# A change to a kernel

A Trainium2 kernel in raw Bass. Each change is traced through the code before it is run; then its result is given, and at the end why.

## The inputs

From the reference program:

~~~python
kernel_name = 'mk_flamingo_gated_d4_seqx_r8_c74a87'
~~~

The reference program's inputs, by name, type and shape:

~~~text
x: float32 [16, 128, 256]
ctx_2048: float32 [16, 128, 256]
mask_BxS2_bk0: bool [16, 128]
g_xattn: float32 [4]
g_ffn: float32 [4]
L0_xattn_decay: float32 []
L0_xattn_W_in: float32 [256, 256]
L0_xattn_b_in: float32 [256]
L0_xattn_W_out: float32 [256, 256]
L0_xattn_b_out: float32 [256]
L0_xattn_gamma: float32 [256]
L0_xattn_beta: float32 [256]
L0_ffn_weight: float32 [256, 256]
L0_ffn_scale_weight: float32 [256]
L0_ffn_bias: float32 [256]
L1_ffn_router_w: float32 [16, 256]
L1_ffn_w_gate: float32 [16, 256, 176]
L1_ffn_w_up: float32 [16, 256, 176]
L1_ffn_w_down: float32 [16, 176, 256]
L1_ffn_sh_gate: float32 [256, 704]
L1_ffn_sh_up: float32 [256, 704]
L1_ffn_sh_down: float32 [704, 256]
L1_ffn_sh_gate_w: float32 [256, 1]
L2_xattn_Wq: float32 [256, 256]
L2_xattn_Wk: float32 [256, 256]
L2_xattn_Wv: float32 [256, 256]
L2_ffn_wa: float32 [256, 16]
L2_ffn_rg: float32 [16, 256, 128]
L2_ffn_rgb: float32 [16, 128]
L2_ffn_rw1: float32 [16, 256, 128]
L2_ffn_rb1: float32 [16, 128]
L2_ffn_rw2: float32 [16, 128, 256]
L2_ffn_rb2: float32 [16, 256]
L2_ffn_sg: float32 [2, 256, 128]
L2_ffn_sgb: float32 [2, 128]
L2_ffn_sw1: float32 [2, 256, 128]
L2_ffn_sb1: float32 [2, 128]
L2_ffn_sw2: float32 [2, 128, 256]
L2_ffn_sb2: float32 [2, 256]
L3_xattn_gamma: float32 []
L3_ffn_gate_weight: float32 [16, 256]
L3_ffn_expert_bias: float32 [16]
L3_ffn_gate_proj: float32 [16, 128, 256]
L3_ffn_up_proj: float32 [16, 128, 256]
L3_ffn_down_proj: float32 [16, 256, 128]
L3_ffn_shared_gate: float32 [128, 256]
L3_ffn_shared_up: float32 [128, 256]
L3_ffn_shared_down: float32 [256, 128]
~~~

## The kernel

This version passes the check below. Parts that the changes do not touch are left out, as marked.

~~~python
from contextlib import ExitStack
import concourse.bass as bass
from concourse import mybir
F32 = mybir.dt.float32
BF16 = mybir.dt.bfloat16
I32 = mybir.dt.int32
U8 = mybir.dt.uint8
ALU = mybir.AluOpType
ACT = mybir.ActivationFunctionType
AX = mybir.AxisListType
ds = bass.ds
P = 128
NB = 16
D = 256
C = D // P
NE = 16
# ... lines 17 to 27 left out
class Chain:
    def __init__(self, eng, sem, base=0):
        self.eng, self.sem, self.base, self.n = eng, sem, base, 0
    def __call__(self, ins):
        ins.then_inc(self.sem, 1)
        self.n += 1
        self.eng.wait_ge(self.sem, self.base + self.n)
        return ins
def flat(ap):
    return ap.rearrange("p a b -> p (a b)")
class At:
# ... lines 39 to 41 left out
    def count(self, each, plus=0):
        if self.j is None:
            return self.k * each + plus
        return self.j * (2 * each) + (self.k * each + plus)
    def of(self, view):
        view = view[:]
        if self.j is None:
            return view[:, self.k:self.k + 1]
        lo = self.k - self.k % 2
        dims = "abcd"[:len(view.shape) - 2]
        pairs = view[:, lo:lo + 2 * self.steps].rearrange(f"p (j u) {' '.join(dims)} -> p j u {' '.join(dims)}", u=2)
        return pairs[:, ds(self.j, 1), self.k % 2]
def each_batch(eng, body):
    body(None, At(0), At(1))
    with eng.Fori(0, NB // 2 - 1) as j:
        body(At(0, j), At(1, j), At(2, j))
        body(At(1, j), At(2, j), At(3, j))
    body(At(NB - 2), At(NB - 1), None)
# ... lines 60 to 71 left out
def _build(nc, io, top):
    def sb(name, shape, dt=F32, at=None):
        return (at or top).enter_context(nc.sbuf_tensor(name, shape, dt))
    bank = [top.enter_context(nc.psum_tensor(f"bank{i}", [P, 512], F32)) for i in range(8)]
    x = sb("x", [P, NB, D])
    xn = sb("xn", [P, NB, D])
# ... lines 78 to 80 left out
    ident = sb("ident", [P, P])
    ones = sb("ones", [P, P])
    neg_half = sb("neg_half", [P, 64])
    stats = sb("stats", [P, NB, 6])
    var = sb("var", [P, 2, NB])
    nmean = sb("nmean", [P, NB])
    rstd = sb("rstd", [P, NB])
    comb = sb("comb", [P, NB, 20])
    xs = sb("xs", [P, 2, D])
# ... lines 90 to 92 left out
    for k, n in PACKED:
        view = pack[:, at:at + n]
        small[k] = view.rearrange("p (c n) -> p c n", c=C) if k in CHUNKED else view
        at += n
    gbias = sb("gbias", [3, 18 * 256], BF16)
    row_in = sb("row_in", [P, NB, 4], I32)
    row_out = sb("row_out", [P, NB, 4], I32)
# ... lines 100 to 107 stand in the diff
    NCH, CH = 6, 18 * 256 // 6
    bias_raw = sb("bias_raw", [3, CH])
    x_loaded, ctx_loaded, ctxT_loaded, pack_loaded, rest_loaded = (
        top.enter_context(nc.semaphore(n)) for n in ("x_loaded", "ctx_loaded", "ctxT_loaded", "pack_loaded",
# ... lines 112 to 126 left out
    def carver(layer=None):
# ... lines 128 to 130 left out
        def carve(shape):
            n = 1
            for k in shape[1:]:
                n *= k
            view = space[0:shape[0], at[0]:at[0] + n]
            at[0] += n
            assert at[0] <= limit
            if len(shape) > 2:
                names = "abcd"[:len(shape) - 1]
                view = view.rearrange(f"p ({' '.join(names)}) -> p {' '.join(names)}",
                                      **{k: v for k, v in zip(names, shape[1:])})
            return view
        return carve
    def setup():
        with ExitStack() as st:
            sem = lambda n: st.enter_context(nc.semaphore(n))
            cleared = sem("su_cleared")
            block = st.enter_context(nc.Block())
            @block.sync
            def _(sp):
                sp.dma_start(x[:], io["x"]).then_inc(x_loaded, 16)
                sp.dma_start(ctx[:], io["ctx"]).then_inc(ctx_loaded, 16)
                sp.dma_start(ctxT[:], io["ctxT"]).then_inc(ctxT_loaded, 16)
# ... lines 154 to 163 left out
            def _(pool):
                nc.gpsimd.memset(ident[:], 0.0).then_inc(cleared, 1)
                nc.gpsimd.memset(ones[:], 1.0)
                nc.gpsimd.memset(neg_half[:], -0.5)
                pool.iota(numbers_i[:], pattern=[[1, 80]], base=0, channel_multiplier=0).then_inc(cleared, 1)
# ... lines 169 to 177 left out
    def finish_vector(dve, own, var_ready, rstd_ready):
        nc.vector.tensor_tensor(nmean[:], stats[:, :, 1], stats[:, :, 4], ALU.add).then_inc(own, 1)
        nc.vector.tensor_tensor(var[:, 0, :], stats[:, :, 1], stats[:, :, 4], ALU.subtract).then_inc(own, 1)
        nc.vector.tensor_tensor(var[:, 1, :], stats[:, :, 2], stats[:, :, 5], ALU.add).then_inc(own, 1)
        dve.wait_ge(own, 3)
        nc.vector.tensor_tensor(var[:, 0, :], var[:, 0, :], var[:, 0, :], ALU.mult).then_inc(own, 1)
        nc.vector.tensor_scalar(var[:, 1, :], var[:, 1, :], 1.0 / D, LN_EPS, ALU.mult, ALU.add).then_inc(own, 1)
        nc.vector.tensor_scalar(nmean[:], nmean[:], -0.5, None, ALU.mult).then_inc(own, 1)
        dve.wait_ge(own, 6)
# ... lines 187 to 189 left out
    def finish_pool(pool, var_ready, rstd_ready):
        pool.wait_ge(var_ready, 1)
        nc.gpsimd.tensor_tensor(rstd[:], var[:, 1, :], neg_half[:, 0:NB], ALU.pow).then_inc(rstd_ready, 1)
    def norm_tile(out, src, t):
        return nc.vector.tensor_scalar(out, t.of(src).rearrange("p a d -> p (a d)"),
                                       t.of(nmean[:]), t.of(rstd[:]), ALU.add, ALU.mult)
    def decay_attention():
        with ExitStack() as st:
            sem = lambda n: st.enter_context(nc.semaphore(f"l0a_{n}"))
# ... lines 199 to 205 stand in the diff
            cw = sb("cw", [P, 2], F32, st)
            bb = sb("bb", [P, C], F32, st)
            sumT = sb("sumT", [P, C, NB], F32, st)
            inT = sb("inT", [P, C, NB], F32, st)
            gg = sb("l0b_gg", [P, 2, D], F32, st)
            tmp = sb("l0b_tmp", [P, 2, D], F32, st)
# ... lines 212 to 217 left out
            def _(dve):
                step = Chain(dve, own)
# ... lines 220 to 227 left out
                with dve.Fori(0, NB) as t:
                    nc.vector.tensor_scalar(xn[:, ds(t, 1), :], x[:, ds(t, 1), :], nmean[:, ds(t, 1)],
                                            rstd[:, ds(t, 1)], ALU.add, ALU.mult).then_inc(based, 1)
                step(nc.vector.tensor_scalar(gg[:, 0, :], small["l0_gamma"], tg_x[:, 0:1], None, ALU.mult))
                nc.vector.tensor_scalar(gg[:, 1, :], small["l0_beta"], tg_x[:, 0:1], None, ALU.mult).then_inc(based, 1)
# ... lines 233 to 240 left out
                dve.wait_ge(based, NB)
                for b in range(NB):
                    dve.wait_ge(pe_done, 3 + b)
                    nc.vector.tensor_tensor(xn[:, b, :], xn[:, b, :], bank[2 + b % 4][:, 0:D], ALU.add).then_inc(summed, 1)
                    if b:
                        dve.wait_ge(summed, b)
                        nc.vector.bn_stats(stats[:, b - 1, :], xn[:, b - 1, :])
                dve.wait_ge(summed, NB)
# ... lines 249 to 263 stand in the diff
                pool.wait_ge(based, NB + 1)
                with pool.Fori(0, NB) as t:
                    nc.gpsimd.tensor_tensor(flat(x[:, ds(t, 1), :]), flat(x[:, ds(t, 1), :]), gg[:, 1, :],
                                            ALU.add).then_inc(based, 1)
                finish_pool(pool, *fin[1][1:])
            @block.tensor
            def _(pe):
                pe.wait_ge(cw_ready, 1)
                pe.wait_ge(ctx_loaded, 16)
                nc.tensor.matmul(bank[0][:, 32:33], ones[:], cw[:, 0:1], start=True, stop=True)
# ... lines 274 to 294 left out
    def linear():
        with ExitStack() as st:
            sem = lambda n: st.enter_context(nc.semaphore(f"l0f_{n}"))
            normed, turned, xT_ready, y_ready, own, added, w_ready, *fin = (
                sem(n) for n in ("normed", "turned", "xT", "y", "own", "added", "w", "fin", "var", "rstd"))
# ... lines 300 to 306 left out
            def _(pe):
                def turn(t):
# ... lines 309 to 312 left out
                    last.then_inc(turned, 1)
                def body(prev, t, nxt, far):
                    if prev is None:
                        turn(t)
                        pe.wait_ge(w_ready, 4)
                    if nxt:
                        turn(nxt)
                    pe.wait_ge(xT_ready, t.count(1, 1))
                    if prev:
                        pe.wait_ge(added, t.count(1, 0))
                    for c in range(C):
                        nc.tensor.matmul(bank[2 + t.u][:, 0:D], xT[:, t.u, c, :], w[:, c, :], start=(c == 0),
                                         stop=False)
                    nc.tensor.matmul(bank[2 + t.u][:, 0:D], ones[0:1, :], small["l0_bias"][0:1, :], start=False,
                                     stop=True).then_inc(y_ready, 1)
                each_batch_far(pe, body)
            @block.scalar
            def _(act):
                def body(prev, t, nxt, far):
                    act.wait_ge(turned, t.count(1, 1))
                    nc.scalar.copy(flat(xT[:, t.u]), bank[t.u][:, 0:D]).then_inc(xT_ready, 1)
                each_batch_far(act, body)
            @block.vector
            def _(dve):
# ... lines 337 to 342 left out
                dve.sem_inc(added, 1)
                def body(prev, t, nxt, far):
                    if prev is None:
                        norm_tile(xs[:, 0, :], x, t).then_inc(normed, 1)
                        norm_tile(xs[:, 1, :], x, nxt).then_inc(normed, 1)
                    if far:
                        dve.wait_ge(turned, t.count(1, 1))
                        norm_tile(xs[:, far.u, :], x, far).then_inc(normed, 1)
                    xt = flat(t.of(x))
                    dve.wait_ge(y_ready, t.count(1, 1))
                    nc.vector.tensor_tensor(xt, xt, bank[2 + t.u][:, 0:D], ALU.add).then_inc(added, 1)
                    dve.wait_ge(added, t.count(1, 2))
                    nc.vector.bn_stats(flat(t.of(stats)), xt)
                each_batch_far(dve, body)
    def masked_attention():
        with ExitStack() as st:
            sem = lambda n: st.enter_context(nc.semaphore(f"l1a_{n}"))
            (normed, turned, xT_ready, s_ready, shift_ready, exp_ready, e_turned, eT_ready, y_ready, own,
             added, *fin) = (sem(n) for n in ("normed", "turned", "xT", "s", "shift", "exp", "et", "eT", "y", "own",
# ... lines 362 to 365 left out
            total = sb("total", [P, 2], F32, st)
# ... lines 367 to 372 left out
            zeroed = sem("zeroed")
            @block.sync
            def _(sp):
                rows = slots_in.rearrange("(t p) d -> p t d", p=P)
                for t in range(0, 80, NB):
                    sp.dma_start(rows[:, t:t + NB, :], xn[:]).then_inc(zeroed, 16)
                sp.wait_ge(zeroed, 16 * 80 // NB)
# ... lines 380 to 383 left out
            def _(pe):
                pe.wait_ge(ctxT_loaded, 16)
                def scores(b):
# ... lines 387 to 390 left out
                    last.then_inc(turned, 1)
# ... lines 392 to 396 left out
                def body(prev, b, nxt, far):
                    if prev is None:
                        scores(b)
                    if nxt:
                        scores(nxt)
                    pe.wait_ge(exp_ready, b.count(1, 1))
                    nc.tensor.transpose(bank[4 + b.u][:, 0:P], e[:, b.u, :], ident[:]).then_inc(e_turned, 1)
                    pe.wait_ge(eT_ready, b.count(1, 1))
                    nc.tensor.matmul(bank[6 + b.u][:, 0:D], eT[:, b.u, :], flat(b.of(ctx)), start=True,
                                     stop=True).then_inc(y_ready, 1)
                each_batch_far(pe, body)
            @block.scalar
            def _(act):
                def copy(b):
                    act.wait_ge(turned, b.count(1, 1))
                    nc.scalar.copy(flat(xT[:, b.u]), bank[b.u][:, 0:D]).then_inc(xT_ready, 1)
                def body(prev, b, nxt, far):
                    if prev is None:
                        copy(b)
                    if nxt:
                        copy(nxt)
                    act.wait_ge(shift_ready, b.count(1, 1))
                    nc.scalar.activation(e[:, b.u, :], score[:, b.u, :], ACT.Exp, bias=shift[:, b.u:b.u + 1],
                                         accum_out=total[:, b.u:b.u + 1]).then_inc(exp_ready, 1)
                each_batch_far(act, body)
            @block.vector
            def _(dve):
# ... lines 424 to 439 left out
                def body(prev, b, nxt, far):
                    if prev is None:
                        norm_tile(xs[:, b.u, :], x, b).then_inc(normed, 1)
# ... lines 443 to 463 left out
    def many_heads():
        H, HD, W = 32, 8, 8 * 9
        carve = carver()
        with ExitStack() as st:
            sem = lambda n: st.enter_context(nc.semaphore(f"l2a_{n}"))
# ... lines 469 to 519 left out
                def body(prev, b, nxt, far):
                    if prev is None:
                        roots(b, None)
                        roots(nxt, None)
                    if far:
                        roots(far, b.count(1, 1))
                each_batch_far(pool, body)
            @block.tensor
            def _(pe):
                def turn(b):
# ... lines 530 to 557 left out
                def body(prev, b, nxt, far):
# ... lines 559 to 564 left out
                    for n in range(8 + 1):
                        if n < 8:
                            c, g = divmod(n, 4)
                            rows = slice(32 * g, 32 * g + 32)
# ... lines 569 to 673 left out
                def body(prev, b, nxt, far):
                    if prev is None:
                        norm(b)
                        norm(nxt)
                        sums(b)
                        scale(b)
                        sums(nxt)
                        spread(b)
                    if far:
                        dve.wait_ge(turned, b.count(1, 1))
                        norm(far)
                    if nxt:
                        scale(nxt)
                    if prev:
                        finish(prev)
                    if far:
                        sums(far)
                    if nxt:
                        spread(nxt)
                    if nxt is None:
                        finish(b)
                each_batch_far(dve, body)
    def channel_heads():
        H, HD, L = 8, 16, D
        scale = HD ** -0.5
        G, N = 4, 8
        carve = carver()
        with ExitStack() as st:
            sem = lambda n: st.enter_context(nc.semaphore(f"l3a_{n}"))
# ... lines 703 to 712 left out
            total = carve([P, 2, 2, H])
# ... lines 714 to 749 left out
                def body(prev, b, nxt):
                    if prev is None:
                        prep(b, None)
                    if nxt:
                        prep(nxt, prev and prev.count(N, N))
                each_batch(pool, body)
            @block.tensor
            def _(pe):
                def scores(b, n):
                    qh, g = divmod(n, G)
                    rows = slice(32 * g, 32 * g + 32)
# ... lines 761 to 767 left out
                def turn(b, n):
# ... lines 769 to 793 left out
                def body(prev, b, nxt):
                    for n in range(N):
                        scores(b, n)
                        if n >= 2:
                            turn(b, n - 2)
                        elif prev:
                            turn(prev, N - 2 + n)
                        if n >= 3:
                            values(b, n - 3)
                        elif prev:
                            values(prev, N - 3 + n)
                        if n == 5 and prev:
                            turn_back(prev)
                    if nxt is None:
                        turn(b, N - 2)
                        values(b, N - 3)
                        turn(b, N - 1)
                        values(b, N - 2)
                        values(b, N - 1)
                        turn_back(b)
# ... lines 814 to 816 left out
                def body(prev, b, nxt):
                    for n in range(N):
                        qh, g = divmod(n, G)
                        act.wait_ge(m_ready, b.count(N, n + 1))
                        for j in range(2):
                            nc.scalar.activation(e[n % 4][:, j, :], S[n % 4][:, j * L:(j + 1) * L], ACT.Exp,
                                                 bias=mx[:, n % 4, j:j + 1], scale=-1.0,
                                                 accum_out=total[:, b.u, qh, 2 * g + j:2 * g + j + 1]
                                                 ).then_inc(e_ready, 1)
                each_batch(act, body)
            @block.vector
            def _(dve):
# ... lines 829 to 838 left out
                def divide(b):
# ... lines 840 to 843 left out
                    nc.vector.tensor_copy(o[:].rearrange("p q h d -> p (q h) d"),
                                          tot.unsqueeze(2).broadcast_to([P, 2 * H, HD])).then_inc(o_ready, 1)
                def add(b):
# ... lines 847 to 852 left out
                    nc.vector.tensor_tensor(flat(b.of(x)), flat(b.of(x)), out[:], ALU.add).then_inc(added, 1)
                    dve.wait_ge(added, b.count(1, 1))
                    nc.vector.bn_stats(flat(b.of(stats)), flat(b.of(x)))
                def body(prev, b, nxt):
                    if prev is None:
                        norm_tile(xs[:, b.u, :], x, b).then_inc(normed, 1)
                    for n in range(N):
                        extremes(b, n)
                        if n >= 2:
                            copy(b, n - 2)
                        elif prev:
                            copy(prev, N - 2 + n)
                        if prev and n == 3:
                            divide(prev)
                        if prev and n == 7:
                            add(prev)
                        if nxt and n == 5:
                            norm_tile(xs[:, nxt.u, :], x, nxt).then_inc(normed, 1)
                    if nxt is None:
                        copy(b, N - 2)
                        copy(b, N - 1)
                        divide(b)
                        add(b)
                each_batch(dve, body)
    def route(layer):
        m = MOE[layer]
        R = 17 if layer == 1 else 16
        router = small[f"l{layer}_router"]
        with ExitStack() as st:
            sem = lambda n: nc.alloc_semaphore(f"r{layer}_{n}")
            turned, xT_ready, l_ready, own, act_done, to_act, taken = (
                sem(n) for n in ("turned", "xT", "l", "own", "act", "ta", "taken"))
            carve = carver(layer)
            t = lambda n, s: carve(s)
            lg = t("lg", [P, NB, R])
            prob = t("prob", [P, NB, PAD])
            rep = t("rep", [P, NB, PAD])
# ... lines 890 to 896 stand in the diff
            normed, xn_ready, *fin = (sem(n) for n in ("normed", "xn", "fin", "var", "rstd"))
            sel_ready, counted, comb_ready, c_turned, cT_ready, b_ready, b_added, tri_ready = (
                sem(n) for n in ("sel", "counted", "comb", "ct", "cT", "b", "ba", "tri"))
            if layer == 2:
# ... lines 901 to 903 left out
            def _(pool):
                nc.gpsimd.memset(before[:], 1.0).then_inc(tri_ready, 1)
                pool.wait_ge(tri_ready, 1)
                nc.gpsimd.affine_select(out=before[:], in_=before[:], compare_op=ALU.is_gt, fill=0.0, base=0,
# ... lines 908 to 911 left out
            def _(pe):
                def turn(b):
                    pe.wait_ge(normed, b.count(1, 1))
                    for c in range(C):
                        last = nc.tensor.transpose(bank[b.u][:, c * P:(c + 1) * P], xs[:, b.u, c * P:(c + 1) * P],
                                                   ident[:])
                    last.then_inc(turned, 1)
                def body(prev, b, nxt, far):
                    if prev is None:
                        turn(b)
                    if nxt:
                        turn(nxt)
                    pe.wait_ge(xT_ready, b.count(1, 1))
                    pe.wait_ge(taken, b.count(1, 1))
                    for c in range(C):
                        last = nc.tensor.matmul(bank[2 + b.u][:, 0:R], xT[:, b.u, c, :], router[:, c, :],
                                                start=(c == 0), stop=(c == C - 1))
                    last.then_inc(l_ready, 1)
                each_batch_far(pe, body)
# ... lines 931 to 937 stand in the diff
                    def turn_comb(t):
                        nc.tensor.transpose(bank[4 + t % 2][0:E, 0:P], comb[:, t, 0:E], ident[:]).then_inc(c_turned, 1)
                    turn_comb(0)
# ... lines 941 to 949 left out
            def _(act):
                def body(prev, b, nxt, far):
                    act.wait_ge(turned, b.count(1, 1))
                    nc.scalar.copy(flat(xT[:, b.u]), bank[b.u][:, 0:D]).then_inc(xT_ready, 1)
                each_batch_far(act, body)
                act.wait_ge(to_act, 1)
                if layer == 1:
                    nc.scalar.activation(prob[:, :, 0:NE], prob[:, :, 0:NE], ACT.Exp).then_inc(act_done, 1)
                    nc.scalar.activation(row[:, 2, :], lg[:, :, NE], ACT.Sigmoid).then_inc(act_done, 1)
# ... lines 959 to 965 left out
            def _(dve):
                bc = lambda a, n=NE: a.unsqueeze(2).broadcast_to([P, NB, n])
                nc.vector.memset(prob[:], FILL).then_inc(own, 1)
                nc.vector.memset(best[:], FILL).then_inc(own, 1)
                finish_vector(dve, *fin)
                dve.sem_inc(taken, 2)
                def body(prev, b, nxt, far):
                    if prev is None:
                        norm_tile(xs[:, 0, :], x, b).then_inc(normed, 1)
                        norm_tile(xs[:, 1, :], x, nxt).then_inc(normed, 1)
                    if far:
                        dve.wait_ge(turned, b.count(1, 1))
                        norm_tile(xs[:, far.u, :], x, far).then_inc(normed, 1)
                    norm_tile(flat(b.of(xn)), x, b).then_inc(xn_ready, 1)
                    dve.wait_ge(l_ready, b.count(1, 1))
                    nc.vector.tensor_copy(flat(b.of(lg)), bank[2 + b.u][:, 0:R]).then_inc(taken, 1)
# ... lines 982 to 984 left out
                dve.wait_ge(own, 2)
                step = Chain(dve, own, 2)
                if layer == 1:
                    step(nc.vector.tensor_reduce(row[:, 0, :], lg[:, :, 0:NE], AX.X, ALU.max))
                    nc.vector.tensor_tensor(prob[:, :, 0:NE], lg[:, :, 0:NE], bc(row[:, 0, :]),
                                            ALU.subtract).then_inc(to_act, 1)
# ... lines 991 to 995 left out
                else:
                    dve.sem_inc(to_act, 1)
# ... lines 998 to 1001 left out
                    else:
# ... lines 1003 to 1007 left out
                        lo = t("lo", [P, NB, 4, 2])
# ... lines 1009 to 1035 left out
                for i in range(NB):
                    nc.vector.max(best[:, i, :], prob[:, i, 0:NE]).then_inc(own, 1)
                step.n += NB
                dve.wait_ge(own, 2 + step.n)
                step(nc.vector.memset(best[:, :, m["k"]:8], FILL))
                for i in range(NB):
                    nc.vector.match_replace(rep[:, i, :], best[:, i, :], prob[:, i, :], TAKEN).then_inc(own, 1)
                step.n += NB
                dve.wait_ge(own, 2 + step.n)
                w = comb[:, :, 0:NE]
                step(nc.vector.tensor_scalar(sel[:], rep[:, :, 0:NE], TAKEN, None, ALU.is_equal))
                dve.sem_inc(sel_ready, 1)
# ... lines 1048 to 1058 left out
                n = m["E"] - NE
                if layer == 1:
                    step(nc.vector.tensor_scalar(row[:, 2, :], row[:, 2, :], tg_f[:, 1:2], None, ALU.mult))
                    step(nc.vector.tensor_copy(comb[:, :, NE:NE + n], bc(row[:, 2, :], n)))
                else:
                    step(nc.vector.memset(comb[:, :, NE:NE + n], 1.0))
                    step(nc.vector.tensor_scalar(comb[:, :, NE:NE + n], comb[:, :, NE:NE + n],
                                                 tg_f[:, layer:layer + 1], None, ALU.mult))
                if layer == 2:
                    dve.sem_inc(comb_ready, 1)
                    for b in range(NB):
                        step(nc.vector.scalar_tensor_tensor(x[:, b, :], xn[:, b, :], tg_f[:, 2:3], x[:, b, :],
                                                            ALU.mult, ALU.add))
# ... lines 1072 to 1111 stand in the diff
        step(nc.vector.memset(mine, 0.0))
        for e in range(NE):
            step(nc.vector.scalar_tensor_tensor(mine, numbers[0:1, 0:routed], nt[0:1, 1, e:e + 1], mine, ALU.is_ge,
                                                ALU.add))
        step(nc.vector.tensor_scalar(mine, mine, NE - 1.0, None, ALU.min))
        step(nc.vector.tensor_copy(tile_expert[:, 0:first + routed], tile_expert_f[:, 0:first + routed]))
    def bias_parts(pool, load, part, b_in, own):
        step = Chain(pool, own)
        for i in range(NCH):
# ... lines 1121 to 1124 left out
            step(nc.gpsimd.tensor_tensor(bias_raw[:], bias_raw[:], part[0][:], ALU.subtract))
            step(nc.gpsimd.tensor_copy(part[1][:], bias_raw[:]))
            step(nc.gpsimd.tensor_tensor(bias_raw[:], bias_raw[:], part[1][:], ALU.subtract))
# ... lines 1128 to 1130 left out
    def slot_experts(layer):
        m = MOE[layer]
        I, parts = m["I"], m["parts"]
        k, shared, first, routed = shape_of(layer)
# ... lines 1135 to 1147 stand in the diff
            ones3 = sb(f"ones3{layer}", [3, P], BF16, st)
# ... lines 1149 to 1159 stand in the diff
                def __init__(self, c, j=None):
                    self.c, self.j = c, j
                def __sub__(self, d):
                    return Tile(self.c - d, self.j)
# ... lines 1164 to 1185 stand in the diff
            @block.gpsimd
            def _(pool):
                for t in range(NB):
                    for i in range(k):
                        pool.indirect_dma_start(out=slots_in, in_=xn[:, t, :], in_offset=None,
                                                out_offset=bass.IndirectOffsetOnAxis(ap=row_in[:, t, i:i + 1], axis=0)
                                                ).then_inc(scattered, 16)
                if layer == 1:
                    bias_parts(pool, lambda i: pool.dma_start(bias_raw[:], io["l2_gub"][:, i * CH:(i + 1) * CH]),
                               part, b_in, b_own)
# ... lines 1196 to 1224 stand in the diff
                    pe.wait_ge(xT_ready, n.count())
                    for c in range(C):
                        last = nc.tensor.matmul(out, xT[:, n.c % 2, c, :], flat(gu_w[:, ds(e, 1), c, :]),
                                                start=(c == 0), stop=(c == C - 1 and layer != 2))
                    if layer == 2:
                        last = nc.tensor.matmul(out, ones3[:], flat(gb[:, ds(e, 1), :]), start=False, stop=True)
                    last.then_inc(gu_ready, 1)
                def turn_h(n):
                    pe.wait_ge(h_ready, n.count())
                    for i in range(parts):
                        last = nc.tensor.transpose(HT[n.c % 2][0:kp, i * P:(i + 1) * P],
                                                   h[:, n.c % 2, i * kp:(i + 1) * kp], ident[:])
                    last.then_inc(h_turned, 1)
                def down(n, e):
                    pe.wait_ge(hT_ready, n.count())
                    pe.wait_ge(y_copied, n.count())
                    for i in range(parts):
                        last = nc.tensor.matmul(Y[n.c % 2][:, 0:D], hT[:, n.c % 2, i, :],
                                                flat(dn_w[:, ds(e, 1), i, :]), start=(i == 0), stop=(i == parts - 1))
                    last.then_inc(y_ready, 1)
                def step(n):
                    e = expert(n - 1) if (n - 1).there() else None
                    if n.there():
                        turn_x(n)
                    if (n - 1).there():
                        gate_up(n - 1, e)
                    e = expert(n - 3) if (n - 3).there() else None
                    if (n - 2).there():
                        turn_h(n - 2)
                    if (n - 3).there():
                        down(n - 3, e)
                each_step(pe, step)
            @block.scalar
# ... lines 1258 to 1264 stand in the diff
                    nc.scalar.activation(h[:, n.c % 2, :], GU[n.c % 2][:, 0:I], func).then_inc(sg_ready, 1)
                def copy_h(n):
                    act.wait_ge(h_turned, n.count())
                    nc.scalar.copy(hT[:, n.c % 2].rearrange("p k t -> p (k t)"),
# ... lines 1269 to 1275 stand in the diff
                            part(n)
                each_step(act, step)
            @block.vector
# ... lines 1279 to 1285 stand in the diff
                    nc.vector.tensor_tensor(h[:, n.c % 2, :], h[:, n.c % 2, :], GU[n.c % 2][:, I:2 * I],
# ... lines 1287 to 1301 stand in the diff
        sets = 4 if n <= 4 else 2
        room = NB // sets
        with ExitStack() as st:
            sem = lambda n: nc.alloc_semaphore(f"c{layer}_{n}")
            ready = [[sem(f"ready{i}_{j}") for j in range(n)] for i in range(sets)]
            added = sem("added")
            block = st.enter_context(nc.Block())
            rows = slots_out[0:first * P].rearrange("(s j u p) d -> p s j u d", p=P, u=sets, s=shared)
# ... lines 1310 to 1322 left out
            def _(sp):
                for i in range(k, n):
                    for t in range(sets):
                        sp.dma_start(xn[:, t * room + i, :], rows[:, i - k, 0, t]).then_inc(ready[t][i], 16)
                with sp.Fori(0, NB // sets - 1) as j:
                    for pair in range(0, sets, 2):
                        for i in range(k, n):
                            for u in (pair, pair + 1):
                                sp.wait_ge(added, j * (sets * n) + place(u, i))
                                sp.dma_start(xn[:, u * room + i:u * room + i + 1, :],
                                             rows[:, i - k, 1:][:, ds(j, 1), u]).then_inc(ready[u][i], 16)
# ... lines 1334 to 1349 left out
    def store():
        with ExitStack() as st:
            block = st.enter_context(nc.Block())
            @block.sync
            def _(sp):
                sp.dma_start(io["out"], x[:]).then_inc(out_stored, 16)
                for k in range(3):
                    if STOP > (0, 4, 6)[k]:
                        sp.wait_ge(moe_loaded[k], 32)
                sp.wait_ge(out_stored, 16)
# ... lines 1360 to 1370 left out
def kernel(**inputs):
# ... lines 1372 to 1375 left out
    def rows(a):
# ... lines 1377 to 1419 left out
    for name, a in arrays.items():
        a = np.ascontiguousarray(a)
        sent[f"in_{name}"] = a
        io[name] = nc.dram_tensor(f"in_{name}", a.shape, mybir.dt.from_np(a.dtype), kind="ExternalInput").ap()
    io["out"] = nc.dram_tensor("out_x", [P, NB, D], F32, kind="ExternalOutput").ap()
    io["slots_in"] = nc.dram_tensor("slots_in", [80 * P, D], F32, kind="Internal").ap()
    io["slots_out"] = nc.dram_tensor("slots_out", [144 * P, D], F32, kind="Internal").ap()
# ... lines 1427 to 1429 left out
~~~

## The check

Each version is built for the chip and then run in the instruction-level simulator with its race detector on. The run must end, and the outputs must be finite and agree with the reference within bounds. A version can fail by a data race, a semaphore race, a deadlock, NaN or inf, wrong values, a read of memory that it has not written, or a refusal by the build. The simulator fills memory that was never written with NaN and refuses most reads of bytes that still belong to an earlier tile.

## Change 1, to the kernel above

~~~diff
--- before.py
+++ after.py
@@ -100,8 +100,8 @@
     weight = sb("weight", [P, NB, 4])
     tile_expert_f = sb("tile_expert_f", [1, 144])
     tile_expert = sb("tile_expert", [1, 144], I32)
-    numbers_i = sb("numbers_i", [1, 80], I32)
-    numbers = sb("numbers", [1, 80])
+    numbers_i = sb("numbers_i", [P, 80], I32)
+    numbers = sb("numbers", [P, 80])
     slots_in, slots_out = io["slots_in"], io["slots_out"]
     tg_x = sb("tg_x", [P, 4])
     tg_f = sb("tg_f", [P, 4])
@@ -199,7 +199,7 @@
             own, pe_done, e_ready, summed, cw_ready, sumT_ready, inT_ready = (
                 sem(n) for n in ("own", "pe", "e", "summed", "cw", "sumT", "inT"))
             fin = [[sem(f"{n}{i}") for n in ("fin", "var", "rstd")] for i in range(2)]
-            based = sem("based")
+            based, scaled_ready, x_ready = sem("based"), sem("scaled"), sem("x")
             K = sb("K", [P, 1], F32, st)
             powers = sb("powers", [P, P], F32, st)
             kbc = sb("kbc", [P, P], F32, st)
@@ -249,15 +249,24 @@
                 step(nc.vector.bn_stats(stats[:, NB - 1, :], xn[:, NB - 1, :]))
                 finish_vector(dve, *fin[1])
                 dve.wait_ge(based, 2 * NB + 1)
-                base = step.n
-                with dve.Fori(0, NB) as t:
-                    step = Chain(dve, own, t * 3 + base)
-                    xt = flat(x[:, ds(t, 1), :])
-                    step(nc.vector.tensor_scalar(tmp[:, 0, :], flat(xn[:, ds(t, 1), :]), nmean[:, ds(t, 1)],
-                                                 rstd[:, ds(t, 1)], ALU.add, ALU.mult))
-                    step(nc.vector.tensor_tensor(tmp[:, 0, :], tmp[:, 0, :], gg[:, 0, :], ALU.mult))
-                    step(nc.vector.tensor_tensor(xt, xt, tmp[:, 0, :], ALU.add))
-                    nc.vector.bn_stats(flat(stats[:, ds(t, 1), :]), xt)
+                def scaled(b):
+                    nc.vector.scalar_tensor_tensor(tmp[:, b.u, :], flat(b.of(xn)), b.of(nmean), gg[:, 0, :], ALU.add,
+                                                   ALU.mult).then_inc(scaled_ready, 1)
+                def body(prev, b, nxt):
+                    if prev is None:
+                        scaled(b)
+                    if prev:
+                        dve.wait_ge(x_ready, b.count(1, 0))
+                        nc.vector.bn_stats(flat(prev.of(stats)), flat(prev.of(x)))
+                    if nxt:
+                        scaled(nxt)
+                    dve.wait_ge(scaled_ready, b.count(1, 1))
+                    nc.vector.scalar_tensor_tensor(flat(b.of(x)), tmp[:, b.u, :], b.of(rstd), flat(b.of(x)), ALU.mult,
+                                                   ALU.add).then_inc(x_ready, 1)
+                    if nxt is None:
+                        dve.wait_ge(x_ready, b.count(1, 1))
+                        nc.vector.bn_stats(flat(b.of(stats)), flat(b.of(x)))
+                each_batch(dve, body)
             @block.gpsimd
             def _(pool):
                 finish_pool(pool, *fin[0][1:])
@@ -890,7 +899,8 @@
             best = t("best", [P, NB, 8])
             row = t("row", [P, 3, NB])
             sel = t("sel", [P, NB, NE])
-            acc = t("acc", [P, NB + 1, NE])
+            acc = t("acc", [P, NE, NB])
+            go_on = t("go_on", [P, NE, NB])
             slot = t("slot", [P, NB, NE])
             nt = t("nt", [P, 2, NE])
             before = t("before", [P, P])
@@ -931,7 +941,7 @@
                 pe.wait_ge(tri_ready, 2)
                 pe.wait_ge(sel_ready, 1)
                 nc.tensor.matmul(bank[2][:, 0:D], before[:], flat(sel[:]), start=True, stop=True)
-                nc.tensor.matmul(bank[3][:, 0:D], ones[:], flat(sel[:]), start=True, stop=True).then_inc(counted, 1)
+                nc.tensor.matmul(bank[3][:, 0:D], ones[:], sel[:].rearrange("p t e -> p e t"), start=True, stop=True).then_inc(counted, 1)
                 if layer == 2:
                     E = m["E"]
                     pe.wait_ge(comb_ready, 1)
@@ -1072,40 +1082,45 @@
                         dve.wait_ge(b_ready, b + 1)
                         nc.vector.tensor_tensor(x[:, b, :], x[:, b, :], bank[6 + b % 2][:, 0:D],
                                                 ALU.add).then_inc(b_added, 1)
-                assign_slots(layer, dve, step, sel, best, acc, slot, nt,
+                assign_slots(layer, dve, step, sel, best, acc, go_on, slot, nt,
                              bank[2][:, 0:D].rearrange("p (t e) -> p t e", t=NB),
-                             bank[3][:, 0:D].rearrange("p (t e) -> p t e", t=NB), counted)
+                             bank[3][:, 0:D].rearrange("p (e t) -> p e t", t=NB), counted)
     def shape_of(layer):
         m = MOE[layer]
         shared = m["E"] - NE
         routed = (m["k"] * NB * P + NE * (P - 1)) // P
-        routed += -routed % 4
+        routed += -routed % 8
         return m["k"], shared, shared * NB, routed
-    def assign_slots(layer, dve, step, sel, best, acc, slot, nt, PRE, CNT, counted):
+    def assign_slots(layer, dve, step, sel, best, acc, go_on, slot, nt, PRE, CNT, counted):
         k, shared, first, routed = shape_of(layer)
-        step(nc.vector.memset(acc[:, 0, :], 0.0))
-        step(nc.vector.memset(nt[:], 0.0))
+        step(nc.vector.memset(go_on[:], 1.0))
+        step(nc.vector.memset(go_on[:, :, 0:1], 0.0))
         dve.wait_ge(counted, 1)
-        for t in range(NB):
-            step(nc.vector.tensor_tensor(acc[:, t + 1, :], acc[:, t, :], CNT[:, t, :], ALU.add))
-        for i in range(NB):
-            step(nc.vector.scalar_tensor_tensor(nt[:, 0, :], acc[:, NB, :], float(i * P), nt[:, 0, :], ALU.is_gt,
-                                                ALU.add))
+        step(nc.vector.tensor_tensor_scan(flat(acc[:]), flat(go_on[:]), flat(CNT), 0.0, ALU.mult, ALU.add))
+        step(nc.vector.tensor_scalar(nt[:, 1, :], acc[:, :, NB - 1], 1.0 / P, None, ALU.mult))
+        step(nc.vector.tensor_tensor(go_on[:], nt[:, 1, :].unsqueeze(2).broadcast_to([P, NE, NB]),
+                                     numbers[:, 0:NB].unsqueeze(1).broadcast_to([P, NE, NB]), ALU.is_gt))
+        step(nc.vector.tensor_reduce(nt[:, 0, :], go_on[:], AX.X, ALU.add))
+        step(nc.vector.tensor_tensor(acc[:], acc[:], CNT, ALU.subtract))
         step(nc.vector.tensor_tensor_scan(nt[:, 1, :], ones[:, 0:NE], nt[:, 0, :], 0.0, ALU.mult, ALU.add))
         step(nc.vector.tensor_tensor(nt[:, 0, :], nt[:, 1, :], nt[:, 0, :], ALU.subtract))
         step(nc.vector.tensor_scalar(nt[:, 0, :], nt[:, 0, :], float(P), 1.0, ALU.mult, ALU.add))
-        step(nc.vector.tensor_tensor(slot[:], acc[:, 0:NB, :], nt[:, 0:1, :].broadcast_to([P, NB, NE]), ALU.add))
+        step(nc.vector.tensor_tensor(slot[:], acc[:].rearrange("p e t -> p t e"),
+                                     nt[:, 0:1, :].broadcast_to([P, NB, NE]), ALU.add))
         step(nc.vector.tensor_tensor(slot[:], slot[:], PRE, ALU.add))
         step(nc.vector.tensor_tensor(slot[:], slot[:], sel[:], ALU.mult))
         for t in range(NB):
-            step(nc.vector.max(best[:, t, :], slot[:, t, :]))
+            nc.vector.max(best[:, t, :], slot[:, t, :]).then_inc(step.sem, 1)
+        step.n += NB
+        dve.wait_ge(step.sem, step.base + step.n)
         step(nc.vector.tensor_scalar(row_in[:, :, 0:k], best[:, :, 0:k], -1.0, None, ALU.add))
         step(nc.vector.tensor_scalar(row_out[:, :, 0:k], best[:, :, 0:k], first * P - 1.0, None, ALU.add))
+        hit = go_on[:]
         for i in range(k):
-            step(nc.vector.tensor_tensor(acc[:, 0:NB, :], slot[:], best[:, :, i:i + 1].broadcast_to([P, NB, NE]),
+            step(nc.vector.tensor_tensor(hit, slot[:], best[:, :, i:i + 1].broadcast_to([P, NB, NE]),
                                          ALU.is_equal))
-            step(nc.vector.tensor_tensor(acc[:, 0:NB, :], acc[:, 0:NB, :], comb[:, :, 0:NE], ALU.mult))
-            step(nc.vector.tensor_reduce(weight[:, :, i], acc[:, 0:NB, :], AX.X, ALU.add))
+            step(nc.vector.tensor_tensor(hit, hit, comb[:, :, 0:NE], ALU.mult))
+            step(nc.vector.tensor_reduce(weight[:, :, i], hit, AX.X, ALU.add))
         for s in range(shared):
             step(nc.vector.memset(tile_expert_f[:, s * NB:(s + 1) * NB], float(NE + s)))
         mine = tile_expert_f[:, first:first + routed]
@@ -1135,13 +1150,14 @@
         total = first + routed
         gu_w, dn_w, kp = moe_views(layer)
         func = ACT.Gelu if layer == 2 else ACT.Silu
-        turns = total // 4 - 1
+        U = 4 if layer == 1 else 8
+        turns = total // U - 1
         with ExitStack() as st:
             sem = lambda n: nc.alloc_semaphore(f"m{layer}_{n}")
             (turned, xT_ready, gu_ready, sg_ready, h_ready, h_turned, hT_ready, y_ready, y_copied, ones_ready,
              scattered) = (sem(n) for n in ("turned", "xT", "gu", "sg", "h", "ht", "hT", "y", "yc", "one", "sc"))
-            loaded = [sem(f"loaded{i}") for i in range(4)]
-            stored = [sem(f"stored{i}") for i in range(4)]
+            loaded = [sem(f"loaded{i}") for i in range(U)]
+            stored = [sem(f"stored{i}") for i in range(U)]
             carve = carver(layer)
             h = carve([P, 2, I])
             hT = carve([kp, 2, parts, P])
@@ -1149,11 +1165,11 @@
             if layer == 1:
                 part = [sb(f"bias_part{i}", [3, CH], BF16, st) for i in range(2)]
                 b_in, b_own = sem("bin"), sem("bown")
-            xg2 = carve([P, 2, D])
-            y = carve([P, 4, D])
+            xg2 = carve([P, U - 2, D])
+            y = carve([P, U, D])
             block = st.enter_context(nc.Block())
             GU, HT, Y, XT = bank[0:2], bank[2:4], bank[4:6], bank[6:8]
-            xg = [xs[:, 0:1], xs[:, 1:2], xg2[:, 0:1], xg2[:, 1:2]]
+            xg = [xs[:, 0:1], xs[:, 1:2]] + [xg2[:, i:i + 1] for i in range(U - 2)]
             if layer == 2:
                 gb = gbias[:].rearrange("p (e n) -> p e n", e=m["E"])
             class Tile:
@@ -1164,22 +1180,22 @@
                 def there(self):
                     return self.j is not None or 0 <= self.c < total
                 def count(self, plus=1):
-                    return self.c + plus if self.j is None else self.j * 4 + (self.c + plus)
+                    return self.c + plus if self.j is None else self.j * U + (self.c + plus)
                 def count_dma(self, plus=1):
-                    turn = (self.c // 4 + plus) * 16
+                    turn = (self.c // U + plus) * 16
                     return turn if self.j is None else self.j * 16 + turn
                 def of(self, view):
                     if self.j is None:
                         return view[:, self.c:self.c + 1]
-                    lo = self.c - self.c % 4
+                    lo = self.c - self.c % U
                     names = " ".join("abcd"[:len(view.shape) - 2])
-                    v = view[:, lo:lo + 4 * turns].rearrange(f"p (j u) {names} -> p j u {names}", u=4)
-                    return v[:, ds(self.j, 1), self.c % 4]
+                    v = view[:, lo:lo + U * turns].rearrange(f"p (j u) {names} -> p j u {names}", u=U)
+                    return v[:, ds(self.j, 1), self.c % U]
             def each_step(eng, step):
-                for c in range(4):
+                for c in range(U):
                     step(Tile(c))
                 with eng.Fori(0, turns) as j:
-                    for c in range(4, 8):
+                    for c in range(U, 2 * U):
                         step(Tile(c, j))
                 for c in range(total, total + 4):
                     step(Tile(c))
@@ -1196,29 +1212,29 @@
             @block.sync
             def _(sp):
                 for s in range(shared):
-                    with sp.Fori(0, NB // 4) as j:
-                        for u in range(4):
-                            sp.wait_ge(turned, j * 4 + (s * NB + u + 1))
-                            src = xn[:].rearrange("p (j u) d -> p j u d", u=4)[:, ds(j, 1), u]
+                    with sp.Fori(0, NB // U) as j:
+                        for u in range(U):
+                            sp.wait_ge(turned, j * U + (s * NB + u + 1))
+                            src = xn[:].rearrange("p (j u) d -> p j u d", u=U)[:, ds(j, 1), u]
                             sp.dma_start(xg[u], src).then_inc(loaded[u], 16)
                 sp.wait_ge(scattered, 16 * NB * k)
-                rows = slots_in[0:routed * P].rearrange("(j u p) d -> p j u d", p=P, u=4)
-                with sp.Fori(0, routed // 4) as j:
-                    for u in range(4):
-                        sp.wait_ge(turned, j * 4 + (first + u + 1))
+                rows = slots_in[0:routed * P].rearrange("(j u p) d -> p j u d", p=P, u=U)
+                with sp.Fori(0, routed // U) as j:
+                    for u in range(U):
+                        sp.wait_ge(turned, j * U + (first + u + 1))
                         sp.dma_start(xg[u], rows[:, ds(j, 1), u]).then_inc(loaded[u], 16)
             @block.tensor
             def _(pe):
-                pe.sem_inc(turned, 4)
+                pe.sem_inc(turned, U)
                 pe.wait_ge(moe_loaded[layer - 1], 32)
                 pe.wait_ge(ones_ready, 1)
                 def expert(n):
                     return pe.value_load(n.of(tile_expert), min_val=0, max_val=m["E"] - 1)
                 def turn_x(n):
-                    pe.wait_ge(loaded[n.c % 4], n.count_dma())
+                    pe.wait_ge(loaded[n.c % U], n.count_dma())
                     for c in range(C):
                         last = nc.tensor.transpose(XT[n.c % 2][:, c * P:(c + 1) * P],
-                                                   flat(xg[n.c % 4])[:, c * P:(c + 1) * P], ident[:])
+                                                   flat(xg[n.c % U])[:, c * P:(c + 1) * P], ident[:])
                     last.then_inc(turned, 1)
                 def gate_up(n, e):
                     out = GU[n.c % 2][:, 0:2 * I]
@@ -1258,7 +1274,7 @@
             def _(act):
                 out_rows = slots_out[0:total * P].rearrange("(t p) d -> p t d", p=P)
                 def copy_x(n):
-                    act.wait_ge(turned, n.count(5))
+                    act.wait_ge(turned, n.count(U + 1))
                     nc.scalar.copy(flat(xT[:, n.c % 2]), XT[n.c % 2][:, 0:D]).then_inc(xT_ready, 1)
                 def gate(n):
                     act.wait_ge(gu_ready, n.count())
@@ -1269,7 +1285,7 @@
                                    HT[n.c % 2][0:kp, 0:parts * P]).then_inc(hT_ready, 1)
                 def store_y(n):
                     act.wait_ge(y_copied, n.count(3))
-                    act.dma_start(n.of(out_rows), y[:, n.c % 4:n.c % 4 + 1, :]).then_inc(stored[n.c % 4], 16)
+                    act.dma_start(n.of(out_rows), y[:, n.c % U:n.c % U + 1, :]).then_inc(stored[n.c % U], 16)
                 def step(n):
                     for part, n in ((copy_x, n), (gate, n - 1), (copy_h, n - 2), (store_y, n - 4)):
                         if n.there():
@@ -1279,7 +1295,7 @@
             def _(dve):
                 nc.vector.memset(ones3[:], 1.0).then_inc(ones_ready, 1)
                 dve.sem_inc(y_copied, 2)
-                for i in range(4):
+                for i in range(U):
                     dve.sem_inc(stored[i], 16)
                 def hidden(n):
                     dve.wait_ge(sg_ready, n.count())
@@ -1287,15 +1303,15 @@
                                             ALU.mult).then_inc(h_ready, 1)
                 def copy_y(n):
                     dve.wait_ge(y_ready, n.count())
-                    dve.wait_ge(stored[n.c % 4], n.count_dma())
-                    nc.vector.tensor_copy(y[:, n.c % 4, :], Y[n.c % 2][:, 0:D]).then_inc(y_copied, 1)
+                    dve.wait_ge(stored[n.c % U], n.count_dma())
+                    nc.vector.tensor_copy(y[:, n.c % U, :], Y[n.c % 2][:, 0:D]).then_inc(y_copied, 1)
                 def step(n):
                     for part, n in ((hidden, n - 1), (copy_y, n - 3)):
                         if n.there():
                             part(n)
                 each_step(dve, step)
-                for i in range(4):
-                    dve.wait_ge(stored[i], (total // 4 + 1) * 16)
+                for i in range(U):
+                    dve.wait_ge(stored[i], (total // U + 1) * 16)
     def combine(layer):
         k, shared, first, routed = shape_of(layer)
         n = k + shared
~~~

### Trace

1. Hunks in order.
 - `numbers_i`, `numbers`: 1 partition becomes 128.
 - Decay attention: new semaphores `scaled_ready`, `x_ready`. The last loop becomes a two-slot pipeline over `tmp`, with `each_batch`.
 - Route: `acc` becomes [P, NE, NB], and `go_on` is new. The counting matmul reads `sel` in (e t) order into bank 3.
 - `shape_of`: rounding to 8.
 - `assign_slots`: the scan, ceiling, slot and `hit` steps are rewritten.
 - `slot_experts`: 4 becomes `U` (4 on layer 1, otherwise 8) in `xg2`, `y`, `loaded`, `stored`, `turned` and the views.

2. `numbers`. Is every partition written before `numbers[:, 0:NB]` is read? `pool.iota(numbers_i[:], ... channel_multiplier=0)` covers the whole tensor, so each partition gets 0..79. The conversion to `numbers` is among the lines left out, so its extent is not printed. A [1, 80] tensor already reserved its bytes on all partitions, so SBUF does not grow here.

3. Decay pipeline, counts.
 - First body: b=0, nxt=1. `scaled(0)` writes `tmp[0]` and `scaled(1)` writes `tmp[1]`. The wait is `scaled_ready` ≥ 1, then x[0] is updated and `x_ready` becomes 1.
 - Loop j=0, b=At(1,0): `b.count(1, 0)` = 1, so batch 0 is done. `bn_stats` runs on batch 0, then `scaled(2)` overwrites `tmp[0]`. Does batch 0's update still read `tmp[0]`? The wait `x_ready` ≥ 1 stands before it and closes that. Then `scaled_ready` ≥ 2, and x[1].
 - Middle j=3, b=At(2,3): the batch is 8. The wait is `x_ready` ≥ 8, nxt is 9, and the next wait is `scaled_ready` ≥ 9.
 - Last loop trip j=6: b=14, nxt=15. Epilogue b=15: waits 15, 16 and 16, and `bn_stats` runs on 14 and 15.
 
 Could `scaled_ready` ≥ 2 be met by increments other than those of batches 0 and 1? All come from VectorE, which the Trainium skill describes as a strict FIFO queue; the third increment comes from a later operation of that queue. The target counts the earliest two.

4. Decay operands and values. The first op gives (xn + nmean)·gamma; the second gives that ·rstd + x. This is the old product in another order. beta is already in x through `dve.wait_ge(based, 2 * NB + 1)`. `b.of(nmean)` is [P, 1] in both static and loop form, as `norm_tile` uses it. `finish_vector` takes `rstd_ready`; its final lines are left out, and the removed loop read `rstd` straight after that call too. Its reads of `stats` are covered by `dve.wait_ge(own, 3)` before the new `bn_stats` writes.

5. Count matmul. The output column is e·16+t, and `CNT` is bank 3 viewed "p (e t) -> p e t", so `CNT[:, e, t]` is the total of tile t for expert e. The moving operand has 256 columns in two free dims, against a 256-column output of 1 KiB, within one bank. Is a strided moving operand illegal? Its partitions still come from dim 0, and each later dim is an element step. Whether the builder wants equal ranks is not printed; the element counts agree.

6. Scan. `go_on` is 1 everywhere and 0 at t=0, both memsets chained. The state is state·go_on + CNT, so it restarts at each expert: for e=1, t=0, old·0 + CNT. `flat(CNT)` is PSUM and `flat(go_on)` is SBUF: one PSUM tensor input, which the skill's PSUM page allows to VectorE. `dve.wait_ge(counted, 1)` stands before it, and PE finishes the bank 2 matmul ahead of the bank 3 one that increments `counted`, since matmuls complete in program order.

7. Ceiling. `nt[:, 1]` = total/128, exact for integers up to 2048. Comparing with 0..15 and summing gives ceil(total/128): 0→0, 1→1, 128→1, 129→2, 2048→16. Does dropping `memset(nt)` leave unwritten bytes? `nt[:, 1]` is fully written by `tensor_scalar` and `nt[:, 0]` by `tensor_reduce` before any read. Then acc − CNT gives the count before tile t; the old `acc[:, 0:NB]` held the same. The second scan leaves inclusive tile ends in `nt[:, 1]`, which `mine` reads as before.

8. Slots and weights. `acc[:].rearrange("p e t -> p t e")` matches `slot`'s [P, NB, NE]. The sixteen `max` writes go to separate rows of `best`, each increments `step.sem`, `step.n += NB`, and the wait is for base + n: all sixteen. `hit` is `go_on` reused; both dims are 16, it is read as [t, e], and each writer is chained. Its last reader, the `tensor_reduce` into `nt[:, 0]`, has been waited for.

9. `routed`: (k·2048 + 2032)//128 = 16k + 15. Rounding to 4 or to 8 both give 16k + 16. With k=4 that is 80, which fits `slots_in`. `first` is 16·shared, so `total` divides by 8.

10. Expert pipeline with U=8, loads. `turned` starts at 8. Tile i needs `turned` ≥ i+1. Tile 0 passes at once; tile 8, into slot 0, needs 9, which is tile 0 transposed. Shared tiles run j=0..1, u=0..7; routed tile `first` begins again at slot 0, since `first` is a multiple of 16. `copy_x` waits count(9): tile 0 needs 9. The constants agree.

11. Loop indices. Tile(8, j): count is 8j+9. Tile(8, j) − 4 = Tile(4, j): `lo`=0, view 0:8·turns, tile 8j+4. At c=15 the slice is 8:total. The last trip j=turns−1 reaches tile total−1, and the epilogue total..total+3 drains `store_y` at n−4. Bank parity by c%2 survives, because 8 is even.

12. Stores. `stored[u]` starts at 16. Tile 0 waits 16; tile 8 waits 32, i.e. tile 0's store fully landed, so `y[0]` may be overwritten. One DMA per slot semaphore is in flight. The final target is (total//8 + 1)·16, the initial 16 plus one 16 per use.

13. Space. `xg2` and `y` grow by 4 KiB each on layers 2 and 3, and the route carve by 240 words net. `space` and `limit` are in lines left out, so the total cannot be formed. Semaphores from `alloc_semaphore` grow by 16; the printed allocations come to about 190 even with n=8 in every combine. The scoped and top-level ones are fewer than 40.

14. Weighing. No fault follows from the printed lines. The riskiest new access is the overwrite of `tmp[:, b.u]` by `scaled(nxt)`, closed by `dve.wait_ge(x_ready, b.count(1, 0))`. What remains is a possible refusal over the carve limit or the three-dim moving operand. The forecast is a pass.

Verdict before the run: it passes the check (chance of passing: 82 in 100).

### Result

The version passed the check.

## Why change 1 passed

A near version failed with a data race:

~~~text
RaceCondition: Single-core race (core 0)
WRITE(l0b_tmp) without proper synchronization with prior op READ(l0b_tmp) which is DVE instruction #94, but this WRITE is only synchronized with DVE instructions through #92.
Prior Instruction I-257 : DVE TensorScalarPtr wait:S[l0a_scaled]>=1 out=[dt.float32@x_set:[[4096, 128], [1, 256]]] in=[dt.float32@l0b_tmp_set:[[512, 128], [1, 256]], dt.float32@rstd_set:[[16, 128], [1, 1]], dt.float32@x_set:[[4096, 128], [1, 256]]] op0=AluOpType.mult reverse0=False op1=AluOpType.add reverse1=False apply_transpose=False is_tensor_scalar_addr=False is_scalar_tensor_tensor=True is_tensor_tensor_scan=False negate_second_output=False  update:S[l0a_x]++1
[cut]
~~~

From that version to this one:

~~~diff
--- before.py
+++ after.py
@@ -256,4 +256,7 @@
                     if prev is None:
                         scaled(b)
+                    if prev:
+                        dve.wait_ge(x_ready, b.count(1, 0))
+                        nc.vector.bn_stats(flat(prev.of(stats)), flat(prev.of(x)))
                     if nxt:
                         scaled(nxt)
@@ -261,7 +264,4 @@
                     nc.vector.scalar_tensor_tensor(flat(b.of(x)), tmp[:, b.u, :], b.of(rstd), flat(b.of(x)), ALU.mult,
                                                    ALU.add).then_inc(x_ready, 1)
-                    if prev:
-                        dve.wait_ge(x_ready, b.count(1, 0))
-                        nc.vector.bn_stats(flat(prev.of(stats)), flat(prev.of(x)))
                     if nxt is None:
                         dve.wait_ge(x_ready, b.count(1, 1))
@@ -1116,9 +1116,10 @@
         step(nc.vector.tensor_scalar(row_in[:, :, 0:k], best[:, :, 0:k], -1.0, None, ALU.add))
         step(nc.vector.tensor_scalar(row_out[:, :, 0:k], best[:, :, 0:k], first * P - 1.0, None, ALU.add))
+        hit = go_on[:]
         for i in range(k):
-            step(nc.vector.tensor_tensor(go_on[:], slot[:], best[:, :, i:i + 1].broadcast_to([P, NB, NE]),
+            step(nc.vector.tensor_tensor(hit, slot[:], best[:, :, i:i + 1].broadcast_to([P, NB, NE]),
                                          ALU.is_equal))
-            step(nc.vector.tensor_tensor(go_on[:], go_on[:], comb[:, :, 0:NE], ALU.mult))
-            step(nc.vector.tensor_reduce(weight[:, :, i], go_on[:], AX.X, ALU.add))
+            step(nc.vector.tensor_tensor(hit, hit, comb[:, :, 0:NE], ALU.mult))
+            step(nc.vector.tensor_reduce(weight[:, :, i], hit, AX.X, ALU.add))
         for s in range(shared):
             step(nc.vector.memset(tile_expert_f[:, s * NB:(s + 1) * NB], float(NE + s)))
~~~

The place most easily broken is the two-slot reuse of `tmp` in the decay loop. `scaled(nxt)` overwrites the slot that the previous batch's update reads. For b=1, `scaled(2)` writes `tmp[:, 0, :]`, which batch 0's `scalar_tensor_tensor` into x took as input. In the passing version `dve.wait_ge(x_ready, b.count(1, 0))` stands before `scaled(nxt)`: `x_ready` ≥ 1 means that batch 0's update has completed.

The near version has the same wait, but after the current batch's update, so after `scaled(nxt)`. Its message names the pair: a WRITE of `l0b_tmp` against the READ by I-257, the update that waits `S[l0a_scaled]>=1` and increments `S[l0a_x]`. That read is DVE instruction #94, while the write was synchronized only through #92. The wait value 1 identifies batch 0's update, so the write is likely `scaled(2)`. Moving the wait and `bn_stats` upward closes it.

The deciding rule comes from the message: queue order on VectorE does not count as completion, so a write after a read of the same bytes on that engine needs a wait or an explicit drain. The skill's Vector page shows the related hazard on silicon for read-after-write only; a chip run of this write-after-read is not run. The `hit` hunk only renames `go_on[:]`.

The trace in hindsight. The forecast was right. Step 3 decided it: it asked whether batch 0's update still reads `tmp[0]` and closed that with `x_ready` ≥ 1; step 14 named the same access as riskiest. Its counts hold: b=1 waits 1, batch 8 waits 8, b=15 waits 15, 16 and 16.

Step 2 (conversion to `numbers`), step 4 (end of `finish_vector`) and step 13 (`space`, `limit`, the full semaphore count) rested on left-out lines; step 5 left the strided moving operand to an unprinted builder rule. The pass settles these for the build and the simulator: `numbers` was filled far enough, the carve fitted, the semaphores sufficed and the operand was accepted. Chip behaviour is not run.

To carry over. When a serial VectorE loop becomes a two-slot pipeline, check that a wait on the previous reader's completion stands before the write that refills its slot, not merely later in the same body.
